# A change to a kernel

A Trainium2 kernel in Tile. Each change is traced through the code before it is run; then its result is given, and at the end why.

## The kernel

This version passes the check below. Parts that the changes do not touch are left out, as marked.

~~~python
import math
from contextlib import ExitStack
import concourse.bass as bass
import concourse.tile as tile
from concourse import mybir
from concourse.masks import make_identity
from concourse._compat import with_exitstack
F32 = mybir.dt.float32
F32R = mybir.dt.float32r
BF16 = mybir.dt.bfloat16
U8 = mybir.dt.uint8
I32 = mybir.dt.int32
U32 = mybir.dt.uint32
AF = mybir.ActivationFunctionType
ALU = mybir.AluOpType
AX = mybir.AxisListType
PSUM = bass.MemoryType.PSUM
DRAM = bass.MemoryType.DRAM
P = 128
EPS = 1e-5
LAMBDA_INIT = 0.8 - 0.6 * math.exp(-0.3 * (1 - 1))
MASKED = -(2.0**100)
EXPERT_TILE = 256
def new(pool, shape, name, dtype=F32, **kw):
    return pool.tile(shape, dtype, name=name, tag=name, **kw)
@with_exitstack
def block_kernel(ctx: ExitStack, tc: tile.TileContext, t: dict, out: bass.AP):
    nc = tc.nc
    x = t["L0_attn_x"]
    B, S, C = x.shape
    NT = B * S
    NTILE = NT // P
    out_t = out.flatten_outer_dims().rearrange("(n p) c -> p n c", p=P)
    const = ctx.enter_context(tc.tile_pool(name="const", bufs=1))
# ... lines 35 to 38 left out
    stat = ctx.enter_context(tc.tile_pool(name="stat", bufs=1))
# ... lines 40 to 42 left out
    work = ctx.enter_context(tc.tile_pool(name="work", bufs=3))
    dp = ctx.enter_context(tc.tile_pool(name="x1", bufs=1, space=DRAM))
    x1 = new(dp, [NT, C], "x1").rearrange("(n p) c -> p n c", p=P)
    layer0(tc, t, x, x1, mv, rstd, work, ident, eps)
    w1p = ctx.enter_context(tc.tile_pool(name="w1", bufs=1, side="right"))
# ... lines 48 to 52 left out
def layer0(tc, t, x, x1, mv, rstd, work, ident, eps):
    nc = tc.nc
    B, S, C = x.shape
    NT = B * S
    NTILE, NBLK = NT // P, NT // 512
    x_t = x.flatten_outer_dims().rearrange("(n p) c -> p n c", p=P)
    E, _, M = t["L0_ffn_gate_proj_w"].shape
    MC = M // P
    GR = EXPERT_TILE
    GT = GR // P
    NJ = 2 * NT // GR + E - 1
    KC = C // P
    NS = S // P
    NTB = S // 512
    HD = 8
    NG = C // (4 * HD)
    NH = NG * 2
    DV = 2 * HD
    NRING = 9
    R = 4 * HD
    with ExitStack() as ctx:
        wp = ctx.enter_context(tc.tile_pool(name="at_w", bufs=1))
        sp = ctx.enter_context(tc.tile_pool(name="at_s", bufs=2))
        xbs = {}
        def load_x(key, blk=None):
            blk = key if blk is None else blk
            xbs[key] = new(sp, [P, 4, C], "xb")
            nc.sync.dma_start(xbs[key], x_t[:, 4 * blk : 4 * blk + 4, :])
        load_x(0)
# ... lines 82 to 89 left out
        with tc.tile_pool(name="at_wl", bufs=1) as wl:
# ... lines 91 to 139 left out
        dp = ctx.enter_context(tc.tile_pool(name="at_d", bufs=1, space=DRAM))
        ps1 = ctx.enter_context(tc.tile_pool(name="at_ps1", bufs=2, space=PSUM))
        ps2 = ctx.enter_context(tc.tile_pool(name="at_ps2", bufs=2, space=PSUM))
        psa = ctx.enter_context(tc.tile_pool(name="at_psa", bufs=1, space=PSUM))
# ... lines 144 to 155 left out
        mps = [shared.enter_context(tc.tile_pool(name="sh", bufs=1))]
        routing = ExitStack()
        rp = routing.enter_context(tc.tile_pool(name="mo_r", bufs=1))
# ... lines 159 to 161 left out
        cw = new(rp, [P, NTILE, E], "cw")
        late = new(sp, [P, 4, C], "late", bufs=1)
        xTs = {}
        def normalise(n, xb):
            xn = new(work, [P, C], "xn", bufs=4)
            nc.vector.tensor_scalar(
                xn, xb, mv[:, n, 0:1], rstd[:, n : n + 1], ALU.subtract, ALU.mult
            )
            return xn
        def prepare(blk):
            ns = slice(4 * blk, 4 * blk + 4)
            xns = []
            def norm():
# ... lines 175 to 177 left out
                for i in range(4):
                    st = new(work, [P, nc.vector.BN_STATS_DIM], "bnst")
                    nc.vector.bn_stats(st, xb[:, i, :])
                    nc.vector.bn_aggr(mv[:, 4 * blk + i, :], st)
                nc.scalar.activation(rstd[:, ns], mv[:, ns, 1], AF.Sqrt, bias=eps)
                nc.vector.reciprocal(rstd[:, ns], rstd[:, ns])
                for i in range(4):
                    xns.append(normalise(4 * blk + i, xb[:, i, :]))
                xTs[blk] = new(sp, [P, KC, 512], "xTb")
            def turn(k):
                tp = new(ps1, [P, 2, 512], "s1")[:, 0]
                for i in range(4):
                    nc.tensor.transpose(
                        tp[:, i * P : (i + 1) * P], xns[i][:, k * P : (k + 1) * P], ident
                    )
                if k % 2 == 0:
                    nc.scalar.copy(xTs[blk][:, k, :], tp)
                else:
                    nc.vector.tensor_copy(xTs[blk][:, k, :], tp)
# ... lines 197 to 209 left out
                if blk:
                    xTs.pop(blk)
                nc.vector.tensor_tensor(
                    lb[:, ns], pl, beta[:, None, :].to_broadcast([P, 4, E]), ALU.add
                )
                nc.scalar.activation(cw[:, ns], pl, AF.Tanh, scale=0.5)
            return [norm] + [lambda k=k: turn(k) for k in range(KC)] + [logits]
        def load_xT(blk):
            xTs[blk] = new(sp, [P, KC, 512], "xTb")
            nc.sync.dma_start(xTs[blk], xnT[:, :, blk * 512 : (blk + 1) * 512])
        scratch = {
            (n, b): new(dp, [2 * NH, *dims, S], f"{n}d{b}")
            for n, dims in (("q", (HD, 2)), ("k", (2, HD)))
            for b in range(B)
        }
        def project_qk(b, T):
            blk = b * NTB + T
            heads = P // HD
            def one(n, e):
                scale = 1.0 / HD if n == "q" else 1.0
                off = C if n == "k" else 0
                pt = new(ps1, [P, 2, 512], "s1")[:, 0]
                for k in range(KC):
                    nc.tensor.matmul(
                        pt,
                        wqk[:, k, off + e * P : off + (e + 1) * P],
                        xTs[blk][:, k, :],
                        start=(k == 0),
                        stop=(k == KC - 1),
                    )
                parts = new(sp, [P, 2, 512], "parts", F32R, bufs=1)
                nc.scalar.activation(parts[:, 0], pt, AF.Copy, scale=scale)
                nc.vector.scalar_tensor_tensor(
                    parts[:, 1], pt, scale, parts[:, 0].bitcast(F32), ALU.mult, ALU.subtract
                )
                dst = scratch[n, b][e * heads : (e + 1) * heads, :, :, T * 512 : (T + 1) * 512]
                for part in range(2):
                    d = dst[:, :, part] if n == "q" else dst[:, part]
                    nc.sync.dma_start(d, parts[:, part].bitcast(F32))
            return [lambda n=n, e=e: one(n, e) for e in range(KC) for n in "kq"]
        vas = {}
        def project_v(b, T):
            def one(i):
                if i == 0:
                    vas[b, T] = new(sp, [P, 4, NH, DV + 1], "va", bufs=NTB + 1)
                    nc.gpsimd.memset(vas[b, T][:, :, :, DV : DV + 1], 1.0)
                pt = new(ps1, [P, 2, 512], "s1")[:, 0]
                xT = xTs[b * NTB + T]
                for k in range(KC):
                    nc.tensor.matmul(
                        pt[:, :C],
                        xT[:, k, i * P : (i + 1) * P],
                        wv[:, k, :],
                        start=(k == 0),
                        stop=(k == KC - 1),
                    )
                nc.scalar.copy(
                    vas[b, T][:, i, :, 0:DV], pt[:, :C].rearrange("p (h d) -> p h d", d=DV)
                )
            return [lambda i=i: one(i) for i in range(4)]
        def load(grp, ch):
            b, T, g = grp["b"], grp["T"], grp["g"]
            for c in [grp["k"][ch]] + [grp["q"]] * (ch == 0):
                for u, last in users[id(c)]:
                    assert u["at"] >= grp["at"] or u.get("through", -1) >= last
            for j in range(4):
                pair, r = j // 2, 64 * (j % 2)
                kd, qd = scratch["k", b][4 * g + j], scratch["q", b][4 * g + j]
                if ch == 0:
                    qd = qd[..., T * 512 : (T + 1) * 512].rearrange("d c n -> (d c) n")
                    nc.sync.dma_start(
                        grp["q"][r : r + R, pair].bitcast(F32),
                        qd[None].to_broadcast([2, 2 * HD, 512]),
                    )
                kd = kd.rearrange("a d n -> (a d) n")[:, None]
                nc.sync.dma_start(
                    grp["k"][ch][r : r + R, pair].bitcast(F32),
                    kd[:, :, ch * 512 : (ch + 1) * 512].to_broadcast([2 * HD, 2, 512]),
                )
            if ch == 0:
                grp["mpart"] = new(sp, [P, 4, 4, NTB], "mpart")
        def first_pass(grp):
            T = grp["T"]
            pts = {}
            def scores(tt, ch, pair, i):
                last = ch == T
                width = (tt + 1) * P if last else 512
                if i:
                    pts[pair] = new(ps1, [P, 2, 512], "s1")
                pt = pts[pair]
                r = 64 * i
                nc.tensor.matmul(
                    pt[:, i, :width],
                    grp["q"][r : r + R + 1, pair, tt * P : (tt + 1) * P],
                    grp["k"][ch][r : r + R + 1, pair, :width],
                    start=True,
                    stop=not last,
                )
                if i:
                    return
                if last:
                    for half in range(2):
                        for head in range(2):
                            h = slice(64 * head, 64 * head + 64)
                            nc.tensor.matmul(
                                pt[:, head, tt * P : width],
                                halves[h, 0, half, :],
                                halves[h, 1, half, :],
                                start=False,
                                stop=half == 1,
                            )
                nc.vector.tensor_reduce(
                    grp["mpart"][:, tt, 2 * pair : 2 * pair + 2, ch : ch + 1],
                    pt[:, :, :width],
                    AX.X,
                    ALU.max,
                )
            def reduce():
                grp["mneg"] = new(sp, [P, 4, 4], "mneg")
                nc.vector.tensor_reduce(
                    grp["mneg"], grp["mpart"][:, :, :, : T + 1], AX.X, ALU.max, negate=True
                )
            def turn():
                pt = new(ps1, [P, 2, 512], "s1")[0:16, 0, :P]
                nc.tensor.matmul(
                    pt, grp["mneg"].rearrange("p t j -> p (t j)"), ident, start=True, stop=True
                )
                mrow = new(sp, [16, P], "mrow", F32R)
                nc.scalar.copy(mrow, pt)
                for j in range(4):
                    r = 64 * (j % 2) + R + 1
                    nc.sync.dma_start(
                        grp["q"][r : r + 1, j // 2].bitcast(F32), mrow[j::4].bitcast(F32)
                    )
            steps = [
                lambda tt=tt, ch=ch, pair=pair, i=i: scores(tt, ch, pair, i)
                for ch in range(T + 1)
                for tt in range(4)
                for pair in range(2)
                for i in (1, 0)
            ]
            return steps, [reduce, turn]
        def second_pass(grp):
            b, T, g = grp["b"], grp["T"], grp["g"]
            nst = 4 * T + 4
            def score(st, j):
                lo = max(0, st - 4 * T) * P
                if (g, st, j) == (0, 0, 0):
                    grp["out"]["ao"] = new(sp, [P, 4, NH, DV], "ao")
                if j == 0:
                    grp[st] = new(sp, [P, 4, 512], "pr", bufs=4)
                pr = grp[st]
                r, pair = 64 * (j % 2), j // 2
                pt = new(ps2, [P, 512], "s2")
                nc.tensor.matmul(
                    pt[:, lo:],
                    grp["k"][st // 4][r : r + R + 2, pair, (st % 4) * P : (st % 4 + 1) * P],
                    grp["q"][r : r + R + 2, pair, lo:],
                    start=True,
                    stop=True,
                )
                nc.scalar.activation(pr[:, j, lo:], pt[:, lo:], AF.Exp)
                if st >= 4 * T:
                    block = pr[:, j, lo : lo + P]
                    nc.gpsimd.affine_select(
                        out=block,
                        in_=block,
                        compare_op=ALU.is_ge,
                        fill=0.0,
                        base=0,
                        pattern=[[1, P]],
                        channel_multiplier=-1,
                    )
            def values(st):
                lo = max(0, st - 4 * T) * P
                pr = grp.pop(st)
                grp["through"] = st
                for j in range(4):
                    nc.tensor.matmul(
                        av[32 * j : 32 * j + DV + 1, lo:],
                        vas[b, st // 4][:, st % 4, 2 * g + j // 2, :],
                        pr[:, j, lo:],
                        start=(st == 0),
                        stop=(st == nst - 1),
                    )
            def copy():
                grp["avs"] = new(sp, [P, 512], "avs", bufs=1)
                nc.scalar.copy(grp["avs"], av)
            def turn():
                pt = new(ps1, [P, 2, 512], "s1")[:, 0]
                for tt in range(4):
                    nc.tensor.transpose(
                        pt[:, tt * P : (tt + 1) * P], grp["avs"][:, tt * P : (tt + 1) * P], ident
                    )
                pt = pt.rearrange("p (t j d) -> p t j d", t=4, j=4)
                r = new(sp, [P, 4, 4, 1], "r")
                nc.vector.reciprocal(r, pt[:, :, :, DV : DV + 1])
                nc.vector.tensor_scalar(r[:, :, 1::2, :], r[:, :, 1::2, :], neglam, None, ALU.mult)
                n = new(sp, [P, 4, 4, DV], "n", bufs=1)
                nc.vector.tensor_tensor(
                    n, pt[:, :, :, 0:DV], r.to_broadcast([P, 4, 4, DV]), ALU.mult
                )
                nc.gpsimd.tensor_tensor(
                    grp["out"]["ao"][:, :, 2 * g : 2 * g + 2, :], n[:, :, 0::2, :], n[:, :, 1::2, :], ALU.add
                )
            return nst, score, values, copy, turn
        def project_out(b, T, out):
            blk = b * NTB + T
            def scale():
                assert blk in stored
                xbs[blk] = late
                if blk < NBLK - 1:
                    xbs[blk] = new(sp, [P, 4, C], "xb")
                    nc.sync.dma_start(xbs[blk], x1[:, 4 * blk : 4 * blk + 4, :])
                ao = out["ao"]
                a = ao.rearrange("p n h d -> p (n h) d")
                ms = new(sp, [P, 4 * NH], "ms", bufs=1)
                for i in range(4):
                    sq = new(sp, [P, NH, DV], "sq", bufs=1)
                    nc.gpsimd.tensor_tensor(sq, ao[:, i], ao[:, i], ALU.mult)
                    nc.vector.tensor_reduce(ms[:, i * NH : (i + 1) * NH], sq, AX.X, ALU.add)
                nc.scalar.activation(ms, ms, AF.Sqrt, bias=eps, scale=1.0 / DV)
                nc.vector.reciprocal(ms, ms)
                nc.gpsimd.tensor_tensor(
                    a, a, ms[:, :, None].to_broadcast([P, 4 * NH, DV]), ALU.mult
                )
            oTs = {}
            def turn(i):
                pt = new(ps1, [P, 2, 512], "s1")
                for k in range(KC):
                    nc.tensor.transpose(
                        pt[:, 0, k * P : (k + 1) * P],
                        out["ao"][:, i].rearrange("p h d -> p (h d)")[:, k * P : (k + 1) * P],
                        ident,
                    )
                oTs[i] = new(sp, [P, KC * P], "oT", bufs=1)
                nc.scalar.copy(oTs[i], pt[:, 0, : KC * P])
            def project(i):
                pt = new(ps1, [P, 2, 512], "s1")[:, 0]
                for k in range(KC):
                    nc.tensor.matmul(
                        pt[:, :C],
                        oTs[i][:, k * P : (k + 1) * P],
                        wo[:, k, :],
                        start=(k == 0),
                        stop=(k == KC - 1),
                    )
                acc = xbs[blk][:, i, :]
                nc.vector.tensor_tensor(acc, acc, pt[:, :C], ALU.add)
                if blk == NBLK - 1:
                    statistics(4 * blk + i, acc)
            def store():
                nc.sync.dma_start(x1[:, 4 * blk : 4 * blk + 4, :], xbs.pop(blk))
                projected.add(blk)
            steps = [scale]
            for i in range(4):
                steps += [lambda i=i: turn(i), lambda i=i: project(i)]
            return steps + [store]
        stored, projected = set(), set()
        def statistics(n, acc):
            st = new(work, [P, nc.vector.BN_STATS_DIM], "bnst")
            nc.vector.bn_stats(st, acc)
            nc.vector.bn_aggr(mv[:, n, :], st)
        zero_rows = xs.rearrange("(i p j) c -> i p (j c)", p=P, i=NJ)
        zeros = new(rp, [P, GR * C // P], "zeros")
        nc.gpsimd.memset(zeros, 0.0)
        ones = new(rp, [P, P], "ones")
        nc.gpsimd.memset(ones, 1.0)
        def clear(i):
            nc.sync.dma_start(zero_rows[i], zeros)
        def route():
            r = {}
            def begin():
                r["lb"], r["cw"] = lb, cw
                r["rank"] = new(rp, [P, NTILE, E], "rank")
                nc.vector.memset(r["rank"], 0.0)
            def ranks(e):
                lb, rank = r["lb"], r["rank"]
                bef = new(rp, [P, NTILE, E], "bef")
                nc.vector.tensor_tensor(
                    bef[:, :, : e + 1],
                    lb[:, :, e : e + 1].to_broadcast([P, NTILE, e + 1]),
                    lb[:, :, : e + 1],
                    ALU.is_gt,
                )
                if e + 1 < E:
                    nc.vector.tensor_tensor(
                        bef[:, :, e + 1 :],
                        lb[:, :, e : e + 1].to_broadcast([P, NTILE, E - e - 1]),
                        lb[:, :, e + 1 :],
                        ALU.is_ge,
                    )
                nc.vector.tensor_tensor(rank, rank, bef, ALU.add)
            def counts():
                sel = new(rp, [P, NTILE, E], "bef")
                nc.vector.tensor_scalar(sel, r["rank"], 2.0, None, ALU.is_lt)
                before = new(rp, [P, P], "before")
                nc.gpsimd.affine_select(
                    out=before, in_=ones, compare_op=ALU.is_gt, fill=0.0, base=0,
                    pattern=[[1, P]], channel_multiplier=-1,
                )
# ... lines 511 to 520 left out
            def sums():
                tot, row = r["tot"], r["row"]
                upto = r["upto"] = new(rp, [P, NTILE, E], "upto")
                for e in range(E):
                    nc.vector.tensor_tensor_scan(
                        upto[:, :, e], ones[:, :NTILE], tot[:, :, e], 0.0, ALU.mult, ALU.add
                    )
                nc.vector.tensor_tensor(row, row, upto, ALU.add)
                nc.vector.tensor_tensor(row, row, tot, ALU.subtract)
# ... lines 530 to 543 left out
                tiles = new(rp, [P, E], "tiles")
# ... lines 545 to 580 left out
                nc.vector.tensor_reduce(r["at"][:, i, :], pick, AX.X, ALU.add)
# ... lines 582 to 587 left out
                    nc.vector.tensor_copy(rows_at, r["at"])
                    nc.vector.tensor_scalar(weight, weight, 0.5, 0.5, ALU.mult, ALU.add)
            return (
                [begin]
                + [lambda e=e: ranks(e) for e in range(E)]
                + [counts, sums, lists]
                + [lambda i=i: picks(i) for i in range(2)]
            )
        def scatter(n):
            if n % 4 == 0:
                load_x(("rows", n // 4), n // 4)
            xn = normalise(n, xbs["rows", n // 4][:, n % 4, :])
            for i in range(2):
                nc.gpsimd.indirect_dma_start(
                    out=xs,
                    out_offset=bass.IndirectOffsetOnAxis(ap=rows_at[:, i, n : n + 1], axis=0),
                    in_=xn,
                    in_offset=None,
                )
        routed = ExitStack()
        def to_routed():
            shared.close()
            mps[0] = routed.enter_context(tc.tile_pool(name="ex", bufs=1))
        def expert_steps():
            steps = []
            jobs = {}
            def put(visit, step, *args):
                steps.append((visit, len(steps), lambda: step(*args)))
            def load_weight(jb, names):
                mp = mps[0]
                if jb["shared"]:
                    srcs = [t[f"L0_ffn_shared_{n}_w"][0] for n in names]
                else:
                    j = jb["j"]
                    e = nc.sync.value_load(expert[0:1, j : j + 1], min_val=0, max_val=E - 1)
                    srcs = [
                        t[f"L0_ffn_{n}_proj_w"][bass.ds(e, 1)].rearrange("o k m -> (o k) m")
                        for n in names
                    ]
                for n, src in zip(names, srcs):
                    w = new(mp, [P, MC, C] if n == "down" else [P, KC, M], f"w_{n}",
                            bufs=1 if n == "down" or jb["shared"] else 2)
                    nc.sync.dma_start(w, src.rearrange("(k p) m -> p k m", p=P))
                    jb[n] = w
            def load_rows(jb):
                j = jb["j"]
                jb["x"] = new(mps[0], [P, GT, C], "x", bufs=2)
                nc.sync.dma_start(
                    jb["x"], xs[j * GR : (j + 1) * GR].rearrange("(i p) c -> p i c", p=P)
                )
            def load_columns(jb):
                j = jb["j"]
                jb["xT"] = new(mps[0], [P, KC, GR], "xT", bufs=2)
                nc.sync.dma_start(jb["xT"], xnT[:, :, j * GR : (j + 1) * GR])
            def turn(jb):
                tp = new(ps1, [P, 2, 512], "s1")[:, 0].rearrange("p (k n) -> p k n", k=KC)
                for k in range(KC):
                    for i in range(GT):
                        nc.tensor.transpose(
                            tp[:, k, i * P : (i + 1) * P], jb["x"][:, i, k * P : (k + 1) * P], ident
                        )
                jb["xT"] = new(mps[0], [P, KC, GR], "xT", bufs=2)
                nc.scalar.copy(jb["xT"], tp)
            def up(jb, m, half):
                mp = mps[0]
                if m == half == 0:
                    jb["hT"] = new(mp, [P, MC, GR], "hT")
                w = jb[("gate", "up")[half]]
                for k in range(KC):
                    nc.tensor.matmul(
                        moe[:, half, :],
                        w[:, k, m * P : (m + 1) * P],
                        jb["xT"][:, k, :],
                        start=(k == 0),
                        stop=(k == KC - 1),
                    )
                if half == 0:
                    th = new(mp, [P, GR], "th")
                    jb["tg"] = new(mp, [P, GR], "tg")
                    nc.scalar.activation(th, moe[:, 0, :], AF.Tanh, scale=0.5)
                    nc.vector.scalar_tensor_tensor(
                        jb["tg"], th, 1.0, moe[:, 0, :], ALU.add, ALU.mult
                    )
                else:
                    nc.vector.scalar_tensor_tensor(
                        jb["hT"][:, m, :], jb["tg"], 0.5, moe[:, 1, :], ALU.mult, ALU.mult
                    )
            def down(jb, i):
                for m in range(MC):
                    nc.tensor.matmul(
                        moe[:, i, :],
                        jb["hT"][:, m, i * P : (i + 1) * P],
                        jb["down"][:, m, :],
                        start=(m == 0),
                        stop=(m == MC - 1),
                    )
                if jb["shared"]:
                    c = jb["c"][:, i, :]
                    nc.vector.tensor_tensor(c, c, moe[:, i, :], ALU.add)
                    return
                if i == 0:
                    jb["y"] = new(mps[0], [P, GT, C], "y")
                nc.scalar.copy(jb["y"][:, i, :], moe[:, i, :])
            def store_rows(jb):
                j = jb["j"]
                nc.sync.dma_start(
                    ys[j * GR : (j + 1) * GR].rearrange("(i p) c -> p i c", p=P), jb["y"]
                )
            def load_base(jb):
                n = GT * jb["j"]
                if n // 4 == NBLK - 1:
                    jb["c"] = late[:, n % 4 : n % 4 + GT, :]
                else:
                    jb["c"] = new(mps[0], [P, GT, C], "c", bufs=2)
                nc.sync.dma_start(jb["c"], x_t[:, n : n + GT, :])
            def store_sum(jb):
                n = GT * jb["j"]
                if n // 4 < NBLK - 1:
                    nc.sync.dma_start(x1[:, n : n + GT, :], jb["c"])
                if n % 4:
                    stored.add(n // 4)
            order = [dict(j=j, shared=True) for j in range(NT // GR)]
            order += [dict(j=j, shared=False) for j in range(NJ)]
            v = 0
            for i, jb in enumerate(order):
                names = ("gate", "up"), ("down",)
                if not jb["shared"]:
                    if jb["j"] == 0:
                        put(v, to_routed)
                        v += 3
                    first = 2.9 if jb["j"] == 0 else 4.5
                    put(v - first, load_rows, jb)
                    put(v - first, load_weight, jb, names[0])
                    put(v - 0.5, load_weight, jb, names[1])
                    put(v - 1.1, turn, jb)
                else:
                    if jb["j"] == 0:
                        put(v - 4, load_weight, jb, names[0] + names[1])
                    else:
                        put(v, lambda jb=jb: jb.update((n, order[0][n]) for n in names[0] + names[1]))
                    put(v - 3.5, load_columns, jb)
                    put(v - 0.4, load_base, jb)
                for half in range(2):
                    for m in range(MC):
                        put(v + m + half / 2, up, jb, m, half)
                    put(v + MC + half / 2, down, jb, half)
                put(v + MC + 1.1, store_sum if jb["shared"] else store_rows, jb)
                v += 5
            return steps, v
        def gather(pair):
            n = GT * pair
            c = late[:, n % 4 : n % 4 + GT, :]
            def load():
                if n // 4 < NBLK - 1:
                    assert n // 4 in projected
                    pairs[pair] = new(mps[0], [P, GT, C], "c", bufs=2)
                    nc.sync.dma_start(pairs[pair], x1[:, n : n + GT, :])
                else:
                    pairs[pair] = c
                for i in range(GT):
                    for o in range(2):
                        y = pairs[pair, i, o] = new(mps[0], [P, C], "yr", bufs=4)
                        nc.gpsimd.indirect_dma_start(
                            out=y,
                            out_offset=None,
                            in_=ys,
                            in_offset=bass.IndirectOffsetOnAxis(
                                ap=rows_at[:, o, n + i : n + i + 1], axis=0
                            ),
                        )
            def add():
                for i in range(GT):
                    acc = pairs[pair][:, i, :]
                    for o in range(2):
                        nc.vector.scalar_tensor_tensor(
                            acc, pairs.pop((pair, i, o)), weight[:, o, n + i : n + i + 1], acc,
                            ALU.mult, ALU.add,
                        )
                    if n // 4 < NBLK - 1:
                        statistics(n + i, acc)
            def store():
                acc = pairs.pop(pair)
                if n // 4 < NBLK - 1:
                    nc.sync.dma_start(x1[:, n : n + GT, :], acc)
            return load, add, store
        pairs = {}
        LEAD, FETCH = 3, 2
        groups, at = [], 0
        for b in range(B):
            for T in range(NTB):
                for g in range(NG):
                    groups.append(dict(b=b, T=T, g=g, at=at, n=4 * T + 4))
                    at += 4 * T + 4
        users = {}
        beside = []
        def place(begin, end, steps):
            for i, step in enumerate(steps):
                beside.append((begin + (end - begin) * i / len(steps), len(beside), step))
        ring = 0
        for i, grp in enumerate(groups):
            end = grp["at"] - LEAD
            begin = groups[i - 1]["at"] - LEAD if i else end - grp["n"]
            grp["q"] = qsts[i % 4]
            grp["k"] = [kcs[(ring + c) % NRING] for c in range(grp["T"] + 1)]
            ring += grp["T"] + 1
            for c, tile_ in enumerate(grp["k"]):
                users.setdefault(id(tile_), []).append((grp, 4 * c + 3))
            users.setdefault(id(grp["q"]), []).append((grp, grp["n"] - 1))
            for ch in range(grp["T"] + 1):
                when = begin - FETCH + ch * (end - begin) / (grp["T"] + 1)
                place(when, when, [lambda grp=grp, ch=ch: load(grp, ch)])
            steps, turned = first_pass(grp)
            place(begin, end, steps)
            place(end - 0.01, end, turned[:1])
            place(end + 1, end + 1, turned[1:])
            if grp["g"] == 0:
                b, T = grp["b"], grp["T"]
                grp["out"] = {}
                before = project_qk(b, T) + project_v(b, T)
                start = begin - FETCH - 2 - 2 * len(before)
                place(start, begin - FETCH - 2, before)
                if i:
                    place(start - 3, start - 3, [lambda blk=b * NTB + T: load_xT(blk)])
            else:
                grp["out"] = groups[i - 1]["out"]
            if grp["g"] == NG - 1:
                end = grp["at"] + grp["n"]
                place(end + 5, end + 14, project_out(grp["b"], grp["T"], grp["out"]))
        place(-60, -59, prepare(0))
        for blk in range(1, NBLK):
            place(4 * blk - 7, 4 * blk - 3, prepare(blk))
        for i in range(NJ):
            place(i - 0.5, i, [lambda i=i: clear(i)])
        place(4 * NBLK - 2, 4 * NBLK + 12, route())
        for n in range(NTILE):
            begin = 4 * NBLK + 14 + 2 * n
            place(begin, begin, [lambda n=n: scatter(n)])
        begin = 4 * NBLK + 15 + 2 * NTILE
        place(begin, begin, [routing.close])
        steps, visits = expert_steps()
        for visit, _, step in sorted(steps, key=lambda x: x[:2]):
            when = 6 + 2 * visit
            when = math.floor(when) + 0.755
            place(when, when, [step])
        begin = 6 + 2 * visits + 3
        for pair in range(NTILE // GT):
            parts = gather(pair)
            when = begin + (at - 4 - begin) * pair / (NTILE / GT)
            for step, later in zip(parts, (0, 4, 5.5)):
                place(when + later, when + later, [step])
        beside.sort(key=lambda x: x[:2])
        def until(time):
            while beside and beside[0][0] <= time:
                beside.pop(0)[2]()
        with tc.manual_schedule(engines={mybir.EngineType.PE, mybir.EngineType.SP}):
            behind = []
            for grp in groups:
                nst, score, values, copy, turn = second_pass(grp)
                for st in range(nst):
                    for j in range(4):
                        until(grp["at"] + st + j / 4 + 0.01)
                        score(st, j)
                        if j == 1:
                            while len(behind) > 1:
                                behind.pop(0)()
                    def after(st=st, nst=nst, values=values, copy=copy, turn=turn, at=grp["at"]):
                        values(st)
                        if st == nst - 1:
                            copy()
                            place(at + nst + 2.75, at + nst + 3, [turn])
                            beside.sort(key=lambda x: x[:2])
                    behind.append(after)
            for after in behind:
                after()
            until(math.inf)
        routed.close()
def load_layer1(tc, t, pool, ident):
    nc = tc.nc
    DI, N = t["L1_attn_A_log"].shape
    C = t["in_projT"].shape[0]
    R = t["dt_projT"].shape[0]
    KC, DC = C // P, DI // P
    F = t["L1_ffn_k1"].shape[0]
    FC = F // P
    w = {}
    w["in"] = new(pool, [P, KC, 2 * DI], "w_in")
    nc.sync.dma_start(w["in"], t["in_projT"].rearrange("(k p) e -> p k e", p=P))
    w["xp"] = new(pool, [P, DC, R + 2 * N], "w_xp")
    nc.sync.dma_start(w["xp"], t["x_projT"].rearrange("(k p) e -> p k e", p=P))
    w["dt"] = new(pool, [R, DI], "w_dt")
    nc.sync.dma_start(w["dt"], t["dt_projT"])
    w["out"] = new(pool, [P, DC, C], "w_out")
    nc.sync.dma_start(w["out"], t["out_projT"].rearrange("(k p) e -> p k e", p=P))
    w["conv"] = new(pool, [P, DC, 4], "w_conv")
    nc.sync.dma_start(w["conv"], t["L1_attn_conv_w"].rearrange("(k p) o j -> p k (o j)", p=P))
    for name, src in (("conv_b", "conv_b"), ("dt_b", "dt_proj_b")):
        w[name] = new(pool, [P, DC, 1], f"w_{name}")
        nc.sync.dma_start(w[name], t[f"L1_attn_{src}"].rearrange("(k p o) -> p k o", p=P, o=1))
    w["D"] = new(pool, [P, DC, P], "w_D")
    NQ, NS = DI // 32, P // 32
    w["A"] = new(pool, [P, NQ * N // NS], "w_A")
    w["sel"] = new(pool, [P, 32], "w_sel")
    nc.vector.tensor_reduce(w["sel"], ident.rearrange("p (r s) -> p r s", s=NS), AX.X, ALU.add)
    ss = new(pool, [P, 3], "w_ss")
    for i in range(3):
        nc.sync.dma_start(ss[:, i : i + 1], t[f"L1_ffn_s{i}"].partition_broadcast(P))
    sign = new(pool, [P, 2], "w_sign")
    nc.scalar.activation(sign, ss[:, 0:2], AF.Sign)
    nc.scalar.activation(ss[:, 0:2], ss[:, 0:2], AF.Abs, scale=2.0)
    w["s"] = new(pool, [P, 1], "w_s")
    nc.vector.tensor_tensor(w["s"], ss[:, 0:1], ss[:, 1:2], ALU.mult)
    nc.vector.tensor_tensor(w["s"], w["s"], ss[:, 2:3], ALU.mult)
    twice = new(pool, [P, 2, 2], "w_twice")
    for i, k in enumerate((2.0, -1.0)):
        nc.vector.tensor_scalar(twice[:, :, i], sign, k, None, ALU.mult)
    w["f0"] = new(pool, [P, KC, F], "w_f0", F32R)
    w["f1"] = new(pool, [P, FC, F], "w_f1", F32R)
    w["f2"] = new(pool, [P, FC, C], "w_f2")
    with tc.tile_pool(name="bits", bufs=2) as bp:
        d = new(bp, [P, DC, 1], "d", bufs=1)
        nc.sync.dma_start(d, t["L1_attn_D_skip"].rearrange("(k p o) -> p k o", p=P, o=1))
        al = new(bp, [P, NQ, N], "al", bufs=1)
        for b in range(NQ):
            src = t["L1_attn_A_log"][32 * b : 32 * b + 32]
            nc.sync.dma_start(al[:, b, :], src[:, None, :].to_broadcast([32, NS, N]))
        own = new(bp, [P, NS], "own", bufs=1)
        nc.vector.tensor_reduce(own, ident.rearrange("p (r s) -> p s r", s=NS), AX.X, ALU.add)
        al = al.rearrange("p b (g s) -> p (b g) s", s=NS)
        nc.vector.tensor_tensor(
            al, al, own[:, None, :].to_broadcast([P, NQ * N // NS, NS]), ALU.mult
        )
        nc.vector.tensor_reduce(w["A"], al, AX.X, ALU.add)
        nc.scalar.activation(w["A"], w["A"], AF.Exp)
        nc.vector.tensor_scalar(w["A"], w["A"], -1.0, None, ALU.mult)
        for k in range(DC):
            nc.vector.tensor_scalar(w["D"][:, k, :], ident, d[:, k, :], None, ALU.mult)
        b0 = new(bp, [P, 2 * KC, F], "b0", U8, bufs=1)
        nc.scalar.dma_start(b0, t["L1_ffn_k0"].rearrange("(k p) f -> p k f", p=P))
        for k in range(KC):
            df = new(bp, [P, F], "df")
            nc.vector.tensor_tensor(df, b0[:, k, :], b0[:, KC + k, :], ALU.subtract)
            nc.vector.tensor_scalar(w["f0"][:, k, :], df, twice[:, 0, 0:1], None, ALU.mult)
        for name, src in (("f1", "L1_ffn_k1"), ("f2", "L1_ffn_k2")):
            n = w[name].shape[2]
            by = (twice[:, 1, 0:1], twice[:, 1, 1:2]) if name == "f1" else (2.0, -1.0)
            bits = t[src].rearrange("(k p) f -> p k f", p=P)
            for h in range(0, FC, 4):
                b1 = new(bp, [P, 4, n], f"b{name}", U8)
                nc.scalar.dma_start(b1, bits[:, h : h + 4, :])
                nc.gpsimd.tensor_scalar(
                    w[name][:, h : h + 4, :], b1, *by, ALU.mult, ALU.add
                )
    return w
def layer1(tc, t, B, S, x1, shift, rstd, work, ident, w, out_t):
    nc = tc.nc
    DI, N = t["L1_attn_A_log"].shape
    R = t["dt_projT"].shape[0]
    C = t["in_projT"].shape[0]
    KC, DC = C // P, DI // P
    F = w["f1"].shape[2]
    FC = F // P
    L = 512
    NSEG = S // L
    Q = 32
    NS = P // Q
    NG = N // NS
    NU = DC * NG * 2
    with ExitStack() as ctx:
        xp = ctx.enter_context(tc.tile_pool(name="l1_x", bufs=1))
        up = ctx.enter_context(tc.tile_pool(name="l1_u", bufs=2))
        fp = ctx.enter_context(tc.tile_pool(name="l1_f", bufs=1))
        dp = ctx.enter_context(tc.tile_pool(name="l1_d", bufs=2, space=DRAM))
        psa = ctx.enter_context(tc.tile_pool(name="l1_psa", bufs=2, space=PSUM))
        psy = ctx.enter_context(tc.tile_pool(name="l1_psy", bufs=1, space=PSUM))
        psf = ctx.enter_context(tc.tile_pool(name="l1_psf", bufs=1, space=PSUM))
        halves = new(psf, [P, 2, 256], "f")
        psm = ctx.enter_context(tc.tile_pool(name="l1_psm", bufs=2, space=PSUM))
        ASIDE = (3, 5, 7, 9, 11, 13, 15, 17, 19, 21, 23, 29)
        one = new(xp, [P, 1], "one")
        nc.gpsimd.memset(one, 1.0)
        beside = []
        count = [0]
        def place(time, step, *args):
            beside.append((time, count[0], lambda: step(*args)))
            count[0] += 1
        def until(time):
            while beside and beside[0][0] <= time:
                beside.pop(0)[2]()
        def load(sg):
            sg["acc"] = new(xp, [P, 4, C], "acc", bufs=2)
            n = 4 * sg["seg"]
            nc.sync.dma_start(sg["acc"], x1[:, n : n + 4, :])
        def norm(sg):
            sg["xn"] = []
            for i in range(4):
                n = 4 * sg["seg"] + i
                xn = new(work, [P, C], "xn", bufs=4)
                nc.scalar.activation(
                    xn, sg["acc"][:, i, :], AF.Identity,
                    scale=rstd[:, n : n + 1], bias=shift[:, n : n + 1],
                )
                sg["xn"].append(xn)
        def turn(sg, k):
            if k == 0:
                sg["xT"] = new(xp, [P, KC, L], "xT", bufs=2)
            tp = sg["m"] = new(psm, [P, L], "m")
            for i in range(4):
                nc.tensor.transpose(
                    tp[:, i * P : (i + 1) * P], sg["xn"][i][:, k * P : (k + 1) * P], ident
                )
        def turned(sg, k):
            nc.scalar.copy(sg["xT"][:, k, :], sg["m"])
        def project_in(sg, c):
            pt = new(psm, [P, L], "m")
            for k in range(KC):
                nc.tensor.matmul(
                    pt, w["in"][:, k, c * P : (c + 1) * P], sg["xT"][:, k, :],
                    start=(k == 0), stop=(k == KC - 1),
                )
            return pt
        def conv_in(sg, c):
            sg["xc", c] = project_in(sg, c)
        def conv_last(sg, c, before):
            pt = sg["xc", c]
            xs = sg["xs", c] = new(xp, [P, L], "xs", bufs=6)
            k = 0 if before is None else 3
            nc.scalar.activation(xs[:, k:], pt[:, k:], AF.Copy, scale=w["conv"][:, c, 3:4])
            if c == 0:
                sg["tail"] = new(xp, [P, DC, 3], "tail", bufs=2)
            nc.scalar.activation(
                sg["tail"][:, c, :], pt[:, L - 3 :], AF.Copy, scale=w["conv"][:, c, 0:1]
            )
# ... lines 1020 to 1036 left out
        def silu(sg, c0):
            for c in range(c0, c0 + 2):
                xs = sg["xs", c]
                nc.scalar.activation(xs, xs, AF.Silu, bias=w["conv_b"][:, c, :])
        def project_x(sg):
            pt = sg["m"] = new(psm, [P, L], "m")[: R + 2 * N]
            for c in range(DC):
                nc.tensor.matmul(
                    pt, w["xp"][:, c, :], sg["xs", c], start=(c == 0), stop=(c == DC - 1)
                )
        def projected_x(sg):
            sg["xd"] = new(xp, [R + 2 * N, L], "xd")
            nc.scalar.copy(sg["xd"], sg["m"])
            sg["bc"] = new(dp, [N, 2, L], "bcd")
            nc.sync.dma_start(sg["bc"].rearrange("s o l -> o s l"), sg["xd"][R:, :])
            sg["dtd"] = new(dp, [2, DC, Q, 4, L], "dtd")
        def load_bc(sg, g):
            bc = sg["bc", g] = new(xp, [P, 2, L], f"bc{g}")
            src = sg["bc"][NS * g : NS * (g + 1)].rearrange("s o l -> s (o l)")
            nc.sync.dma_start(
                bc.rearrange("p o l -> p (o l)"), src[None].to_broadcast([Q, NS, 2 * L])
            )
        def project_dt(sg, c):
            pt = sg["e1", c] = new(psm, [P, L], "m")
            nc.tensor.matmul(
                pt, w["dt"][:, c * P : (c + 1) * P], sg["xd"][0:R, :], start=True, stop=True
            )
        def dt_parts(sg, c):
            pt = sg["e1", c]
            e, d = new(xp, [P, L], "e"), new(xp, [P, L], "d", bufs=2)
            sg["e", c], sg["d", c] = e, d
            nc.scalar.activation(e, pt, AF.Abs, bias=w["dt_b"][:, c, :])
            nc.scalar.activation(d, pt, AF.Relu, bias=w["dt_b"][:, c, :])
        def dt_exp(sg, c):
            e = sg["e", c]
            nc.scalar.activation(e, e, AF.Exp, scale=-1.0)
            nc.scalar.activation(sg["e1", c], e, AF.Identity, bias=one)
        def dt_log(sg, c):
            sg["lg", c] = new(xp, [P, L], "lg", bufs=2)
            nc.scalar.activation(sg["lg", c], sg["e1", c], AF.Ln)
        def dt_rest(sg, c):
            e, e1 = sg["e", c], sg["e1", c]
            nc.vector.scalar_tensor_tensor(e, e1, 1.0, e, ALU.subtract, ALU.subtract)
        def dt_sum(sg, c):
            d = sg["d", c]
            nc.gpsimd.tensor_tensor(d, d, sg["lg", c], ALU.add)
            nc.gpsimd.tensor_tensor(d, d, sg["e", c], ALU.subtract)
            dx = sg["lg", c]
            nc.gpsimd.tensor_tensor(dx, d, sg["xs", c], ALU.mult)
        def store_dt(sg, c):
            for o, src in enumerate((sg["d", c], sg["lg", c])):
                nc.sync.dma_start(sg["dtd"][o, c].rearrange("r b l -> b r l"), src)
            sg["stored", c] = True
        def load_dt(sg, c, half, o):
            assert sg["stored", c]
            name = ("dtr", "dxr")[o]
            r = sg[name, c, half] = new(xp, [P, 2, L], name, bufs=3)
            src = sg["dtd"][o, c, :, 2 * half : 2 * half + 2].rearrange("r b l -> r (b l)")
            nc.sync.dma_start(
                r.rearrange("p i l -> p (i l)"), src[:, None, :].to_broadcast([Q, NS, 2 * L])
            )
        def project_z(sg, c):
            sg["pz", c] = project_in(sg, DC + c)
        def gate(sg, c0):
            for c in range(c0, c0 + 2):
                sg["z", c] = new(xp, [P, L], "z", bufs=4)
                nc.scalar.activation(sg["z", c], sg.pop(("pz", c)), AF.Silu)
        def gated(sg, c):
            z = sg["z", c]
            nc.vector.tensor_tensor(z, sg.pop(("y", c)), z, ALU.mult)
        def project_out(sg, i):
            pt = sg["out", i] = new(psm, [P, L], "m")[:, :C]
            for c in range(DC):
                nc.tensor.matmul(
                    pt, sg["z", c][:, i * P : (i + 1) * P], w["out"][:, c, :],
                    start=(c == 0), stop=(c == DC - 1),
                )
        def projected_out(sg, i):
            acc = sg["acc"][:, i, :]
            nc.vector.tensor_tensor(acc, acc, sg["out", i], ALU.add)
            if i == 3:
                n = 4 * sg["seg"]
                nc.sync.dma_start(out_t[:, n : n + 4, :], sg["acc"])
        def sign_network(sg, begin):
            h = {}
            order = [0]
            def half_bank():
                order[0] += 1
                return halves[:, order[0] % 2, :]
            def x_high(half):
                h["x"] = new(fp, [P, KC, 2, 256], "xhl", F32R)
                nc.scalar.copy(
                    h["x"][:, :, 0, :], sg["xT"][:, :, half * 256 : half * 256 + 256]
                )
            def x_low(half):
                x = sg["xT"][:, :, half * 256 : half * 256 + 256]
                nc.gpsimd.tensor_tensor(
                    h["x"][:, :, 1, :], x, h["x"][:, :, 0, :].bitcast(F32), ALU.subtract
                )
            def multiply(src, dst, wname, nk, m):
                if m == 0:
                    h[dst] = (
                        new(fp, [P, FC, 2, 256], dst, F32R) if dst == "h1" else new(fp, [P, FC, 256], dst)
                    )
                pt = h["p", dst, m] = half_bank()
                for k in range(nk):
                    for part in range(2):
                        nc.tensor.matmul(
                            pt, w[wname][:, k, m * P : (m + 1) * P], h[src][:, k, part, :],
                            start=(k + part == 0), stop=(k + 1 + part == nk + 1),
                        )
            def high(dst, m):
                hi = h[dst][:, m, :] if dst == "h2" else h[dst][:, m, 0, :]
                nc.scalar.activation(hi, h["p", dst, m], AF.Relu)
            def low(dst, m):
                hi = h[dst][:, m, 0, :]
                nc.vector.scalar_tensor_tensor(
                    h[dst][:, m, 1, :], h["p", dst, m], 0.0, hi.bitcast(F32), ALU.max, ALU.subtract
                )
            def last(i):
                pt = h["p", i] = half_bank()[:, :C]
                for k in range(FC):
                    nc.tensor.matmul(
                        pt, h["h2"][:, k, i * P : (i + 1) * P], w["f2"][:, k, :],
                        start=(k == 0), stop=(k == FC - 1),
                    )
            def add(half, i):
                acc = sg["acc"][:, 2 * half + i, :]
                nc.vector.scalar_tensor_tensor(acc, h["p", i], w["s"], acc, ALU.mult, ALU.add)
            times = [0.6 * m for m in range(FC)] + [5.3 + 1.1 * m for m in range(FC)] + [13.9, 15.2]
            for half in range(2):
                for i in range(2 * FC + 2):
                    t = begin + NU / 2 * half + times[i]
                    if i == 0:
                        place(t - 2, x_high, half)
# ... lines 1172 to 1228 left out
        tiles = {}
        def begin_u(n):
            if n >= len(units):
                return
            sg, c, g, half = units[n]
            u = new(up, [P, 2, L], "u", bufs=5)
            tiles[n] = [u]
            nc.gpsimd.tensor_tensor(
                u, sg["dxr", c, half], sg["bc", g][:, 0:1, :].to_broadcast([P, 2, L]), ALU.mult
            )
        def begin_a(n):
            if n >= len(units):
                return
            sg, c, g, half = units[n]
            a = new(psa, [P, 2, L], "a")
            tiles[n].append(a)
            for i in range(2):
                k = (4 * c + 2 * half + i) * NG + g
                nc.scalar.activation(
                    a[:, i, :], sg["dtr", c, half][:, i, :], AF.Exp, scale=w["A"][:, k : k + 1]
                )
        def accumulate(n):
            sg, c, g, _ = units[n]
            if g == 0:
                y = sg["y", c] = new(psy, [P, L], "y")
                nc.tensor.matmul(y, w["D"][:, c, :], sg["xs", c], start=True, stop=False)
            for j in range(4):
                u = tiles[n + j // 2][0]
                nc.tensor.matmul(
                    sg["y", c][Q * j : Q * (j + 1), :], w["sel"], u[:, j % 2, :],
                    start=False, stop=(g == NG - 1),
                )
            del tiles[n], tiles[n + 1]
# ... lines 1262 to 1301 left out
_AS_IS = [
# ... lines 1303 to 1308 left out
_TRANSPOSED = {
# ... lines 1310 to 1315 left out
def kernel(**inputs):
# ... lines 1317 to 1323 left out
    laid["gamma_rows"] = np.tile(given["L0_attn_gamma"], 8).reshape(128, 1)
# ... lines 1325 to 1329 left out
    for k, a in laid.items():
        a = np.ascontiguousarray(a)
        arrays[f"in_{k}"] = a
        args[k] = nc.dram_tensor(
# ... lines 1334 to 1336 left out
    out = nc.dram_tensor("out", shape, F32, kind="ExternalOutput").ap()
# ... lines 1338 to 1342 left out
~~~

## The check

Each version is built for the chip and then run in the instruction-level simulator with its race detector on. The run must end, and the outputs must be finite and agree with the reference within bounds. A version can fail by a data race, a semaphore race, a deadlock, NaN or inf, wrong values, a read of memory that it has not written, or a refusal by the build. The simulator fills memory that was never written with NaN and refuses most reads of bytes that still belong to an earlier tile. Tile gives a tile its slot at its first write; tiles of one tag take their slots in the order in which the code first writes them, while other ready work may be reordered; a deadlock over slots is found when the kernel is built.

## Change 1, to the kernel above

~~~diff
--- before.py
+++ after.py
@@ -826,10 +826,10 @@
         place(begin, begin, [routing.close])
         steps, visits = expert_steps()
         for visit, _, step in sorted(steps, key=lambda x: x[:2]):
-            when = 6 + 2 * visit
+            when = 6 + 2.15 * visit
             when = math.floor(when) + 0.755
             place(when, when, [step])
-        begin = 6 + 2 * visits + 3
+        begin = 6 + 2.15 * visits + 3
         for pair in range(NTILE // GT):
             parts = gather(pair)
             when = begin + (at - 4 - begin) * pair / (NTILE / GT)
~~~

### Trace

1. The diff has two hunks in one place. Hunk 1 changes `when = 6 + 2 * visit` to `6 + 2.15 * visit` for each expert step; it moves steps that use `moe`, `s1`, `w_*`, `x`, `xT`, `hT`, `y` and `c`. Hunk 2 changes `begin = 6 + 2 * visits + 3` to `6 + 2.15 * visits + 3`; it moves the start of the gather, and `(at - 4 - begin) * pair / (NTILE / GT)` changes the spacing of pairs, which use `c` (bufs=2), `yr` (bufs=4) and `late`. No shape, index or operand changes.

2. Sizes. `turn(jb)` splits 512 columns into KC by GR=256, so KC=2, C=256 and NG=8. `NRING = 9` fits two groups of four chunks plus one, which suggests NTB=4, S=2048. B and E are not printed. With NTB=4 each batch adds 8*(4+8+12+16)=320 to `at`. B=1 with E=8 would give `begin`=325 against 316, a negative spacing, so B=2 is the likely smallest value: `at`=640, NT=4096, NTILE=32, NBLK=8. With E=8, NJ=32+7=39.

3. Do expert steps change order among themselves? The list is sorted by visit, `floor` is monotone, and ties keep their append order through `len(beside)`. The order of `load_rows`, `turn`, `up`, `down` and `store_rows` stays as it was.

4. Early steps: shared job 0 `load_weight` has visit -4: when was -2 then -1.245, and is now -2.6 then -2.245. `load_columns` has visit -3.5: -0.245 becomes -1.245. It reads columns 0..255 of `xnT`, block 0, prepared at -60..-59. Job 2, visit 6.5, lands at 19.755 and needs block 1, prepared by about 1. No inversion arises, on the printed placement; the write of `xnT` is left out.

5. Is `assert blk in stored` still met? Block 0: `scale` is placed at 32+5=37. Job 1 stores at visit 5+MC+1.1; with MC=4 this is 10.1, so 27.755. Block 1 needs 101 and is stored near 49. Later blocks have more slack.

6. Routed start: scatter ends near 32+14+62=108 and `routing.close` is at 111. `to_routed` at visit 80 moves from 166 to 178, and `load_rows` follows at visit 80.1. Both remain after the scatter.

7. Gather. Visits = 5*(16+39)+3 = 278. Before: begin = 565, spacing = (636-565)/16 = 4.44. After: begin = 606.7, spacing = 29.3/16 = 1.83. The parts sit at offsets 0, 4 and 5.5.

8. Old order: load(0) 0, add(0) 4, load(1) 4.44, store(0) 5.5, load(2) 8.88. With `c` bufs=2, load(2) follows store(0). New order: load(0) 0, load(1) 1.83, load(2) 3.66, add(0) 4, store(0) 5.5. The third `c` is first written, by `nc.sync.dma_start(pairs[pair], x1[...])`, before `nc.sync.dma_start(x1[...], acc)` of pair 0.

9. Can the SP queue swap these two? `tc.manual_schedule(engines={mybir.EngineType.PE, mybir.EngineType.SP})` keeps SP in code order. load(2) needs the slot of pair 0's `c`, which is released only after its last reader, store(0). store(0) stands behind load(2) on SP. The cycle holds for every pair below the last block, so pairs 0 to 2 meet it.

10. Does `yr` add a second cycle? load(1) takes four new `yr` tiles before add(0) is emitted. Those gathers are on the Pool queue and add(0) on Vector, neither of which is manual, and add(0) needs only load(0)'s data. The wait resolves by itself; `c` is the hard one.

11. `assert n // 4 in projected`: pair 12 (block 6) loads at 606.7+22=629; block 6 ends at 512 and is stored by 526. The assertion holds. The last pair's add to `late` is near 638, before `scale` at 645.

12. How far does the result depend on B and E? The cycle needs spacing below 2.75. With E=4, visits=258, spacing would be 4.5 and the order safe; with B=4 and E=8 it would be about 4.8. The old spacing of 4.44 at B=2, E=8, just above the offset of 4 that lets four `yr` suffice, supports those sizes, though it does not prove them.

13. Weighing: expert steps keep their order and their producers. The gather compression puts a third `c` load ahead of the store that frees its slot on an in-order SP queue, so the forecast is a slot deadlock, found when the kernel is built. What remains open is the unseen sizes.

Verdict before the run: it deadlocks (chance of passing: 27 in 100).

### Result

The version deadlocked.

~~~text
DeadlockException: Deadlock detected!
Tile c_26673 (needed by I-26674, InstDMACopy from kernel.py::744) is waiting for a slot of tag 'c' (without tag= or offset=, a tile's tag is its name) of pool 'ex' (bufs=2); all of that tag's slots are held by c_26531, c_26608.
Tile yr_26759 (needed by I-26762, InstDMACopy from kernel.py::750) is waiting for a slot of tag 'yr' (without tag= or offset=, a tile's tag is its name) of pool 'ex' (bufs=4); all of that tag's slots are held by yr_26675, yr_26679, yr_26683, yr_26687.
If the tiles on a line above must be live at the same time, raise bufs= for their tag or give some of them another tag.
  line 1338, in kernel: with tile.TileContext(nc) as tc:
~~~

## Trying a fix

Steps 8 and 9 found this fault: `c_26673` is the third `c` load, waiting on both held slots; step 10's `yr_26759` waits behind that pair's `yr`. With two `c` slots, each store must again precede the load reusing its slot; the patch makes the fixed offsets scale with the pair spacing.

~~~diff
--- before.py
+++ after.py
@@ -833,6 +833,7 @@
         for pair in range(NTILE // GT):
             parts = gather(pair)
-            when = begin + (at - 4 - begin) * pair / (NTILE / GT)
-            for step, later in zip(parts, (0, 4, 5.5)):
+            gap = (at - 4 - begin) / (NTILE / GT)
+            when = begin + gap * pair
+            for step, later in zip(parts, (0, 0.9 * gap, 1.24 * gap)):
                 place(when + later, when + later, [step])
         beside.sort(key=lambda x: x[:2])
~~~

For any positive gap the order becomes load, add, next load, store, then the load after that, so two `c` and four `yr` slots suffice and no space is added. The 2.15 placement stays. With the trace's sizes the gap is about 1.83 and the last add falls near 636, before `scale` at 645. The remaining risks are a negative gap at other sizes, or a fault hidden behind the deadlock; both look less likely than a pass. Chance of passing: 84 in 100.

The patched version passed the check.

The pass confirms that restoring the order of loads, adds and stores removes the deadlock; the patched version was not run on a chip. It cures the fault and keeps both lines with 2.15. Each add is again placed before the next load, as it was before the change by the trace's sizes, and each store still comes after that load. More `c` slots would be another place to mend, space permitting. The pass prints no gap or times, so 1.83 and 636 still rest on inferred sizes.

## Why change 1 failed

The rule is that a load which reuses a slot must not stand, on an in-order queue, ahead of the store that frees that slot. Here `manual_schedule` with `mybir.EngineType.SP` fixes the order of both DMAs, and `bufs=2` limits `c` to two live tiles. Before the change, by the sizes inferred in the trace, the third load at 8.88 came after the first store at 5.5.

On a chip. The build stops while the instructions are being ordered, so no program exists and nothing reaches a chip.

The trace in hindsight. The forecast was right. Steps 8 and 9 decided it. The recount from the inferred sizes gives 278 visits, `begin` 606.7, spacing 1.83 and a threshold of 2.75, as written. Step 10 also holds: the four `yr` tiles held are numbered after `c_26673`, so by their numbers they belong to its pair, whose add waits for that `c`. The pass does not test this step, since the patch also puts each add back before the next load. Step 1 counts two hunks where the diff prints one hunk with two edits; nothing rests on that count. Steps 2 and 12 rested on inferred B and E. The message settles that two `c` tiles were held when the third load came, though it does not print the sizes. The pass of the patched version showed no second fault.

To carry over. When start times are rescaled and a window is squeezed, recompute the spacing of its iterations and count how many tiles of each tag are loaded before the first store or read that frees one. A load and its freeing store on the same in-order queue need at least that many slots, or an order that puts each store ahead of the load that reuses its slot.
